# First trip of the two-buffer loops written out ahead of the loop by a shared helper, in the routing prologue and both expert phases

A Trainium2 kernel in raw Bass, reviewed for correctness before it was run.

## The reference

~~~python
import numpy as np
import jax
import jax.numpy as jnp
def _softmax(x, axis=-1):
    return jax.nn.softmax(x, axis=axis)
def _gelu(x):
    return jax.nn.gelu(x, approximate=True)
def _silu(x):
    return jax.nn.silu(x)
def _sigmoid(x):
    return jax.nn.sigmoid(x)
def _layernorm(x, axis=-1, eps=1e-05):
    m = jnp.mean(x, axis=axis, keepdims=True)
    v = jnp.var(x, axis=axis, keepdims=True)
    return (x - m) / jnp.sqrt(v + eps)
def _scatter_add(tgt, idx, src, axis=0):
    return tgt.at[idx].add(src)
def _segment_sum(src, seg, n):
    return jax.ops.segment_sum(src, seg, n)
kernel_name = 'mk_macaron_d1_jaxref_r8_fdc081'
def setup_inputs(seed: int=0):
    np.random.seed(seed)
    _w = jnp.asarray
    def _L0_attn_setup():
        import jax, jax.numpy as jnp
        import numpy as np
        EMBED_DIM = 128
        NUM_HEADS = 16
        HEAD_DIM = EMBED_DIM // NUM_HEADS
        MASKED = True
        key = jax.random.key(seed)
        ks = jax.random.split(key, 9)
        B, S, E = (4, 256, EMBED_DIM)
        sc = 1.0 / np.sqrt(E)
        return {'x': jax.random.normal(ks[0], (B, S, E), jnp.float32), 'wq': jax.random.normal(ks[1], (E, E), jnp.float32) * sc, 'bq': jax.random.normal(ks[2], (E,), jnp.float32) * 0.02, 'wk': jax.random.normal(ks[3], (E, E), jnp.float32) * sc, 'bk': jax.random.normal(ks[4], (E,), jnp.float32) * 0.02, 'wv': jax.random.normal(ks[5], (E, E), jnp.float32) * sc, 'bv': jax.random.normal(ks[6], (E,), jnp.float32) * 0.02, 'wo': jax.random.normal(ks[7], (E, E), jnp.float32) * sc, 'bo': jax.random.normal(ks[8], (E,), jnp.float32) * 0.02}
    _L0_attn_in = _L0_attn_setup()
    def _L0_ffn_setup():
        import jax, jax.numpy as jnp
        import numpy as np
        N_EXP = 8
        TOP_K = 2
        CAPACITY_FACTOR = 1.25
        key = jax.random.key(seed)
        ks = jax.random.split(key, 5)
        B, T, D = (4, 128, 128)
        H = 4 * D
        E = N_EXP
        x = jax.random.normal(ks[0], (B, T, D), jnp.float32)
        gate_w = jax.random.normal(ks[1], (D, E), jnp.float32) * 0.02
        c_fc = jax.random.normal(ks[2], (E, D, H), jnp.float32) * 0.02
        fc_bias = jnp.zeros((E, 1, H), jnp.float32)
        c_proj = jax.random.normal(ks[3], (E, H, D), jnp.float32) * 0.02
        proj_bias = jnp.zeros((E, 1, D), jnp.float32)
        return dict(x=x, gate_w=gate_w, c_fc=c_fc, fc_bias=fc_bias, c_proj=c_proj, proj_bias=proj_bias)
    _L0_ffn_in = _L0_ffn_setup()
    _d = {'L0_attn_x': _L0_attn_in['x'], 'L0_attn_wq': _L0_attn_in['wq'], 'L0_attn_bq': _L0_attn_in['bq'], 'L0_attn_wk': _L0_attn_in['wk'], 'L0_attn_bk': _L0_attn_in['bk'], 'L0_attn_wv': _L0_attn_in['wv'], 'L0_attn_bv': _L0_attn_in['bv'], 'L0_attn_wo': _L0_attn_in['wo'], 'L0_attn_bo': _L0_attn_in['bo'], 'L0_ffn_gate_w': _L0_ffn_in['gate_w'], 'L0_ffn_c_fc': _L0_ffn_in['c_fc'], 'L0_ffn_fc_bias': _L0_ffn_in['fc_bias'], 'L0_ffn_c_proj': _L0_ffn_in['c_proj'], 'L0_ffn_proj_bias': _L0_ffn_in['proj_bias']}
    _x0 = _d['L0_attn_x']
    _d['L0_attn_x'] = jax.random.normal(jax.random.fold_in(jax.random.key(seed), 1), (4, 1024, 128), dtype=_x0.dtype)
    del _x0
    return _d
def reference(L0_attn_x, L0_attn_wq, L0_attn_bq, L0_attn_wk, L0_attn_bk, L0_attn_wv, L0_attn_bv, L0_attn_wo, L0_attn_bo, L0_ffn_gate_w, L0_ffn_c_fc, L0_ffn_fc_bias, L0_ffn_c_proj, L0_ffn_proj_bias):
    def _L0_attn_ref(x, wq, bq, wk, bk, wv, bv, wo, bo):
        import jax, jax.numpy as jnp
        import numpy as np
        EMBED_DIM = 128
        NUM_HEADS = 16
        HEAD_DIM = EMBED_DIM // NUM_HEADS
        MASKED = True
        B, S, E = x.shape
        H, Dh = (NUM_HEADS, HEAD_DIM)
        def split(t):
            return t.reshape(B, S, H, Dh).transpose(0, 2, 1, 3)
        q = split(x @ wq.T + bq)
        k = split(x @ wk.T + bk)
        v = split(x @ wv.T + bv)
        scale = Dh ** 0.5
        scores = jnp.einsum('bhsd,bhtd->bhst', q, k) / scale
        if MASKED:
            causal = jnp.tril(jnp.ones((S, S), dtype=bool))
            scores = jnp.where(causal, scores, -jnp.inf)
        weights = jax.nn.softmax(scores, axis=-1)
        ctx = jnp.einsum('bhst,bhtd->bhsd', weights, v)
        ctx = ctx.transpose(0, 2, 1, 3).reshape(B, S, E)
        return ctx @ wo.T + bo
    def _L0_ffn_ref(x, gate_w, c_fc, fc_bias, c_proj, proj_bias):
        import jax, jax.numpy as jnp
        import numpy as np
        N_EXP = 8
        TOP_K = 2
        CAPACITY_FACTOR = 1.25
        B, T, D = x.shape
        n = B * T
        E, k = (N_EXP, TOP_K)
        cap = int(CAPACITY_FACTOR * n * k / E)
        xt = x.reshape(n, D)
        logits = xt @ gate_w
        top_logits, top_idx = jax.lax.top_k(logits, k)
        masked = jnp.full_like(logits, -jnp.inf)
        masked = masked.at[jnp.arange(n)[:, None], top_idx].set(top_logits)
        router_probs = jax.nn.softmax(masked, axis=-1)
        exp_mask = jax.nn.one_hot(top_idx, E, dtype=jnp.int32)
        exp_mask = jnp.transpose(exp_mask, (1, 0, 2))
        exp_rank = jnp.cumsum(exp_mask.reshape(k * n, E), axis=0) - 1
        exp_rank = exp_rank.reshape(k, n, E)
        exp_mask = exp_mask * (exp_rank < cap).astype(jnp.int32)
        used_capacity = jnp.sum(exp_mask, axis=(0, 1))
        exp_rank = jnp.sum(exp_mask * exp_rank, axis=-1)
        exp_weights = exp_mask.astype(x.dtype) * router_probs[None]
        rank_oh = jax.nn.one_hot(exp_rank, cap, dtype=x.dtype)
        cb_weight = jnp.einsum('kne,knc->nec', exp_weights, rank_oh)
        sec_mask = (cb_weight != 0).astype(x.dtype)
        exp_batches = jnp.einsum('nec,nd->ecd', sec_mask, xt)
        h = jnp.einsum('ecd,edh->ech', exp_batches, c_fc) + fc_bias
        h = jax.nn.gelu(h, approximate=False)
        exp_out = jnp.einsum('ech,ehd->ecd', h, c_proj) + proj_bias
        out = jnp.einsum('nec,ecd->nd', cb_weight, exp_out)
        return out.reshape(B, T, D)
    x = L0_attn_x
    x = x + 0.5 * _L0_ffn_ref(_layernorm(x, axis=-1), L0_ffn_gate_w, L0_ffn_c_fc, L0_ffn_fc_bias, L0_ffn_c_proj, L0_ffn_proj_bias)
    x = x + _L0_attn_ref(_layernorm(x, axis=-1), L0_attn_wq, L0_attn_bq, L0_attn_wk, L0_attn_bk, L0_attn_wv, L0_attn_bv, L0_attn_wo, L0_attn_bo)
    x = x + 0.5 * _L0_ffn_ref(_layernorm(x, axis=-1), L0_ffn_gate_w, L0_ffn_c_fc, L0_ffn_fc_bias, L0_ffn_c_proj, L0_ffn_proj_bias)
    return x
_drawn_inputs = setup_inputs
def setup_inputs(seed=0):
    import zlib
    import numpy as np
    out = dict(_drawn_inputs(seed))
    spreads = {'L0_ffn_fc_bias': (0.0, 0.452), 'L0_ffn_proj_bias': (0.0, 0.1)}
    factors = {'L0_attn_bq': 8.0, 'L0_attn_bk': 8.0, 'L0_attn_bo': 2.694}
    for name, (base, spread) in spreads.items():
        noise = np.random.default_rng([zlib.crc32(name.encode()), seed]).standard_normal(out[name].shape)
        drawn = base * np.exp(spread * noise) if base else spread * noise
        out[name] = jnp.asarray(drawn.astype(out[name].dtype))
    for name, factor in factors.items():
        out[name] = (out[name] * factor).astype(out[name].dtype)
    return out
~~~

## The kernel before

This version passed the check below.

Parts that the change does not touch are left out, as marked.

~~~python
import concourse.bass as bass
from concourse import mybir
from contextlib import ExitStack
def macaron_block_kernel(nc, x, wq, bq, wk, bk, wv, bv, wo, bo, gate_w, c_fc, fc_bias, c_proj, proj_bias, out):
    f32, bf16, i32 = mybir.dt.float32, mybir.dt.bfloat16, mybir.dt.int32
    ALU, ACT, AX = mybir.AluOpType, mybir.ActivationFunctionType, mybir.AxisListType
    P = 128
    B, S, D = x.shape
    N = B * S
    E, _, F = c_fc.shape
    FB = F // P
    T = S // P
    NH, DH = 16, D // 16
    TOPK = 2
    CAP = int(1.25 * N * TOPK / E)
    CT = CAP // P
    EPS = 1e-5
    NEG = -3.0e38
    ROW = D + 4
    C_ID, C_P0, C_P1 = D, D + 1, D + 2
    SKIP = 1.0e6
    HS = 4
    NG = NH // HS
    Q_PART = [0, 0, 0, 1, 1, 2]
    K_PART = [0, 1, 2, 0, 1, 0]
    KS = len(Q_PART) * DH
    HALF = S // 2
    SCALE = float(DH) ** -0.5
    VW = 32
    UNITS = [(1, k) for k in range(T)] + [(0, k) for k in range(T // 2)]
    NU = len(UNITS)
# ... lines 32 to 35 left out
    MASKED = [u for u in range(NU) if UNITS[u][1] * P >= UNITS[u][0] * HALF]
    AUNITS = []
# ... lines 38 to 44 left out
    NA = len(AUNITS)
    A_IN_SLOT = [6, 6, 6, 6, 6, 4, 3, 1, 5, 3, 2, 0]
    assert sum(A_IN_SLOT) == NA and sum(A_IN_SLOT[:6]) >= NA1
    A_FROM = [sum(A_IN_SLOT[:u]) for u in range(NU + 1)]
    U_MA = 8
# ... lines 50 to 72 left out
    PRO = ["x_t0", "x_t1", "q0", "q1", "k0", "k1", "v0", "v1", ("max1", 0)]
    FIRST_USES, MID_USES, LAST_USES = bank_uses(True, False), bank_uses(False, False), bank_uses(False, True)
    TAIL = [("ctx0", NG - 1), "o_t0", "o_t1", "o_p0", "o_p1", "r_t0", "r_t1", "r_lg", "r_rk"]
    TAIL_AT = len(PRO) + len(FIRST_USES) + (B - 2) * len(MID_USES) + len(LAST_USES)
    xf = x.rearrange("b s d -> (b s) d")
    bucket = nc.dram_tensor("bucket", [E * 2 * CAP, ROW], f32, kind="Internal").ap()
    mid = nc.dram_tensor("mid", [N + CAP, D], f32, kind="Internal").ap()
    last = nc.dram_tensor("last", [N + CAP, D], f32, kind="Internal").ap()
    q_stack = nc.dram_tensor("q_stack", [B * NH * KS, S], bf16, kind="Internal").ap()
    k_stack = nc.dram_tensor("k_stack", [B * NH * KS, S], bf16, kind="Internal").ap()
    max_rows = nc.dram_tensor("max_rows", [2 * 3 * HS, HALF], bf16, kind="Internal").ap()
    whole = ExitStack()
    with whole:
        def maker(stack):
            def make(name, shape, dt=f32):
                return stack.enter_context(nc.sbuf_tensor(name, shape, dt))
            return make
        def sem(name):
            return whole.enter_context(nc.semaphore(name))
        sb = maker(whole)
        two_banks = [whole.enter_context(nc.psum_tensor(f"banks{i}", [P, 2, 512], f32)) for i in range(4)]
# ... lines 94 to 141 left out
        row_ix = [sb(f"row_ix{i}", [P, TOPK, T], i32) for i in range(2)]
        scattered = [sem(f"scattered{i}") for i in range(2)]
        r_stat, r_rstd, r_rows, r_hot, r_exp, r_idx, r_chain = (
            sem(n) for n in ("r_stat", "r_rstd", "r_rows", "r_hot", "r_exp", "r_idx", "r_chain"))
        passed = sem("passed")
        def wait(eng, s, n):
            if not (isinstance(n, int) and n <= 0):
                eng.wait_ge(s, n)
        def wait_apart(eng, s, n):
            wait(eng, s, n)
            if not isinstance(n, int):
                eng.sem_inc(passed, 1)
        class Steps:
            def __init__(self, eng, s, base, total):
                self.eng, self.s, self.base, self.total, self.k = eng, s, base, total, 0
            def __call__(self, ins):
                ins.then_inc(self.s, 1)
                self.k += 1
                self.eng.wait_ge(self.s, self.base + self.k)
            def end(self):
                assert self.k == self.total, (self.k, self.total)
        ROUTER_STEPS = 20
        def router_stats(dve, xin, call):
            for t in range(T):
                i = nc.vector.bn_stats(stat[:, t, :], xin[:, t, :])
# ... lines 167 to 171 left out
            dve.wait_ge(r_chain, call * ROUTER_STEPS + 2)
            nc.vector.tensor_scalar(var_e[:], mv[:, :, 1], EPS, None, ALU.add).then_inc(r_stat, 1)
        def router_rstd(pool, call):
            wait_apart(pool, r_stat, call + 1)
            nc.gpsimd.tensor_tensor(rstd[:], var_e[:], half_neg[:], ALU.pow).then_inc(r_rstd, 1)
        def router_norm(dve, xin, call, buf, use):
            dve.wait_ge(r_rstd, call + 1)
            wait(dve, scattered[buf], use * 16 * TOPK * T)
            nc.vector.tensor_copy(rows[buf][:, :, C_ID], tok_id[:])
            for t in range(T):
                i = nc.vector.tensor_scalar(rows[buf][:, t, 0:D], xin[:, t, :], mv[:, t, 0:1], rstd[:, t:t + 1],
                                            ALU.subtract, ALU.mult)
            i.then_inc(r_rows, 1)
        def router_transpose(pe, call, buf, half, tb, full):
            if half == 0:
                pe.wait_ge(r_rows, call + 1)
            for t in range(4):
                i = nc.tensor.transpose(tb[:, t * P:(t + 1) * P], rows[buf][:, 4 * half + t, 0:D], ident[:])
            i.then_inc(full, 1)
        def router_logits(pe, lb, full):
            for t in range(T):
                i = nc.tensor.matmul(lb[:, t * E:(t + 1) * E], xT[:, t * P:(t + 1) * P], gate[:], start=True, stop=True)
            i.then_inc(full, 1)
        def router_top2(dve, lb, call, evac, evac_n):
            step = Steps(dve, r_chain, call * ROUTER_STEPS + 2, ROUTER_STEPS - 2)
            nc.vector.tensor_scalar(tok_id[:], tok_id[:], float(S), None, ALU.add)
# ... lines 198 to 217 left out
        def router_ranks(pe, call, rb, full):
            pe.wait_ge(r_hot, 2 * call + 1)
            W = TOPK * E
# ... lines 221 to 227 left out
        def router_rows(dve, call, buf, rb, evac, step):
            W = TOPK * E
            tk = taken[:].rearrange("p k e -> p (k e)")
            step(nc.vector.tensor_tensor(ranks[:].rearrange("p t k e -> p t (k e)"),
                                         rb[:, 0:T * W].rearrange("p (t w) -> p t w", w=W),
                                         tk[:, None, :].broadcast_to([P, T, W]), ALU.add))
            nc.vector.tensor_tensor(tk, tk, rb[:, T * W:T * W + W], ALU.add).then_inc(evac, 1)
            step(nc.vector.tensor_tensor(ranks[:], ranks[:], hot[:], ALU.mult))
            step(nc.vector.tensor_reduce(rank[:], ranks[:], AX.X, ALU.add))
# ... lines 237 to 245 left out
            nc.vector.tensor_tensor(row_ix[buf][:].rearrange("p k t -> p t k"), place_in[:], slot0[:],
                                    ALU.add).then_inc(r_idx, 1)
            step.end()
        def router_scatter(pool, buf, n):
# ... lines 250 to 253 left out
        def router_windows(dve, s, at):
            nc.vector.tensor_scalar(firsts[:], taken[:, 0, :], float(CAP), None, ALU.min).then_inc(s, 1)
            dve.wait_ge(s, at + 1)
            nc.vector.tensor_tensor(total[:], firsts[:], taken[:, 1, :], ALU.add)
            nc.vector.tensor_tensor(window[:], e_base[:], firsts[:], ALU.subtract)
            nc.vector.tensor_tensor(is_first[:], slot_of[:, None, :].broadcast_to([P, E, CT]),
                                    firsts[:, :, None].broadcast_to([P, E, CT]), ALU.is_lt).then_inc(s, 1)
            dve.wait_ge(s, at + 2)
            nc.vector.tensor_tensor(is_used[:], slot_of[:, None, :].broadcast_to([P, E, CT]),
                                    total[:, :, None].broadcast_to([P, E, CT]), ALU.is_lt).then_inc(s, 1)
        s_in, s_w, s_gate, s_zero, s_fill, s_copy = (sem(n) for n in ("s_in", "s_w", "s_gate", "s_zero", "s_fill", "s_copy"))
        s_iota, s_const, s_cdve, s_wt, s_wev = (sem(n) for n in ("s_iota", "s_const", "s_cdve", "s_wt", "s_wev"))
        r1_ld = [sem(f"r1_ld{i}") for i in range(2)]
        r1_full, r1_evac, win1 = sem("r1_full"), sem("r1_evac"), sem("win1")
        with ExitStack() as part:
            sb1 = maker(part)
            zero = sb1("zero", [P, 2 * CAP // P * ROW])
            wraw = sb1("wraw", [P, 4, P])
            braw = sb1("braw", [E * FB, P])
            xin = [sb1(f"xin{i}", [P, T, D]) for i in range(2)]
            block = part.enter_context(nc.Block())
            NCONST = 9
            @block.sync
            def _(sp):
                with nc.sync.Fori(0, B // 2) as h:
                    for buf in range(2):
                        wait_apart(sp, r_rows, 2 * h)
                        sp.dma_start(xin[buf][:], xf[bass.ds((2 * h + buf) * S, S), :].rearrange("(t p) d -> p t d", p=P)
                                     ).then_inc(r1_ld[buf], 16)
            @block.gpsimd
            def _(pool):
                nc.gpsimd.iota(iota_i[:, 0:CT], pattern=[[P, CT]], base=0, channel_multiplier=1)
                nc.gpsimd.iota(iota_i[:, 32:32 + T], pattern=[[P, T]], base=0, channel_multiplier=1)
                nc.gpsimd.iota(iota_i[:, 48:48 + E], pattern=[[-1, E]], base=E, channel_multiplier=0).then_inc(s_iota, 1)
                wait_apart(pool, s_cdve, 1)
                for tile_ in (ident, identb):
                    nc.gpsimd.affine_select(out=tile_[:], in_=tile_[:], compare_op=ALU.not_equal, fill=1.0, base=0,
                                            pattern=[[-1, P]], channel_multiplier=1).then_inc(s_const, 1)
                nc.gpsimd.affine_select(out=before[:], in_=before[:], compare_op=ALU.is_gt, fill=0.0, base=0,
                                        pattern=[[1, P]], channel_multiplier=-1).then_inc(s_const, 1)
                nc.gpsimd.affine_select(out=causal[:, 512 - P:512], in_=causal[:, 512 - P:512], compare_op=ALU.is_ge,
                                        fill=NEG, base=0, pattern=[[-1, P]], channel_multiplier=1).then_inc(s_const, 1)
                def scatter(call, buf, more):
                    wait_apart(pool, r_idx, call + 1)
                    for n in range(TOPK * T):
                        router_scatter(pool, buf, n)
                        if n == 3 and more:
                            router_rstd(pool, call + 1)
                router_rstd(pool, 0)
                wait_apart(pool, s_fill, 16 * E)
                with nc.gpsimd.Fori(0, B // 2 - 1) as h:
                    scatter(2 * h, 0, True)
                    scatter(2 * h + 1, 1, True)
                scatter(B - 2, 0, True)
                scatter(B - 1, 1, False)
                for buf in range(2):
                    wait_apart(pool, scattered[buf], B // 2 * 16 * TOPK * T)
            @block.vector
            def _(dve):
                nc.vector.memset(ident[:], 0.0)
                nc.vector.memset(identb[:], 0.0)
                nc.vector.memset(before[:], 1.0)
                nc.vector.memset(causal[:], 0.0).then_inc(s_cdve, 1)
                nc.vector.memset(zero[:], 0.0).then_inc(s_zero, 1)
                nc.vector.memset(onesb[:], 1.0)
# ... lines 319 to 324 left out
                nc.vector.memset(sign[:, :, 1], 1.0)
                nc.vector.memset(slot0[:, :, 0], 2.0 * CAP * E + CAP - 1)
                nc.vector.memset(slot0[:, :, 1], 2.0 * CAP * E + CAP)
                dve.wait_ge(s_iota, 1)
                nc.vector.tensor_copy(slot_of[:], iota_i[:, 0:CT])
                nc.vector.tensor_copy(tok_id0[:], iota_i[:, 32:32 + T])
                nc.vector.tensor_copy(tok_id[:], iota_i[:, 32:32 + T])
                nc.vector.tensor_copy(place[:], iota_i[:, None, 48:48 + E].broadcast_to([P, T, E]))
                nc.vector.tensor_scalar(spare[:], iota_i[:, 0:CT], float(N), None, ALU.add)
                nc.vector.tensor_scalar(e_base[:], iota_i[:, 48:48 + E], -2.0 * CAP, 2.0 * CAP * E + CAP, ALU.mult,
                                        ALU.add).then_inc(s_cdve, 1)
                dve.wait_ge(s_cdve, 2)
                with nc.vector.Fori(0, B // 2) as h:
                    for buf in range(2):
                        call = 2 * h + buf
                        dve.wait_ge(r1_ld[buf], 16 * h + 16)
                        router_stats(dve, xin[buf], call)
                        router_norm(dve, xin[buf], call, buf, h)
                        dve.wait_ge(r1_full, 4 * call + 3)
                        step = router_top2(dve, bank[0], call, r1_evac, 4 * call + 3)
                        dve.wait_ge(r1_full, 4 * call + 4)
                        router_rows(dve, call, buf, bank[0], r1_evac, step)
                dve.wait_ge(r_chain, B * ROUTER_STEPS)
                dve.wait_ge(r1_evac, 4 * B)
                router_windows(dve, win1, 0)
                for n, w in enumerate((wqT, wkT, wvT, woT)):
                    dve.wait_ge(s_wt, n + 1)
                    nc.vector.tensor_copy(w[:], bank[1 + n][:, 0:P])
                dve.wait_ge(s_wt, 5)
                nc.vector.tensor_copy(bias_up[:], bank[5][:, 0:E * FB])
            @block.scalar
            def _(act):
                act.dma_start(gate[:], gate_w).then_inc(s_gate, 16)
                act.wait_ge(s_zero, 1)
# ... lines 359 to 367 left out
                act.dma_start(bo_r[:], bo.rearrange("(o n) -> o n", o=1).broadcast_to([P, D])).then_inc(s_w, 16)
                act.dma_start(mid[0:N, :], xf).then_inc(s_copy, 16)
                for dst in (mid, last):
                    act.dma_start(dst[N:N + CAP, :].rearrange("(p r) d -> p (r d)", p=P), zero[:, 0:CT * D]).then_inc(s_copy, 16)
                with nc.scalar.Fori(0, B) as call:
                    for half in range(2):
                        act.wait_ge(r1_full, 4 * call + half + 1)
                        nc.scalar.copy(xT[:, half * 512:half * 512 + 512], bank[0][:]).then_inc(r1_evac, 1)
                    router_exp(act, call)
                act.wait_ge(s_copy, 48)
                act.wait_ge(s_w, 16 * 9)
            @block.tensor
            def _(pe):
                pe.wait_ge(s_const, 4)
                pe.wait_ge(s_gate, 16)
                with nc.tensor.Fori(0, B // 2) as h:
                    for buf in range(2):
                        call = 2 * h + buf
                        for half in range(2):
                            pe.wait_ge(r1_evac, 4 * call + half)
                            router_transpose(pe, call, buf, half, bank[0], r1_full)
                        pe.wait_ge(r1_evac, 4 * call + 2)
                        router_logits(pe, bank[0], r1_full)
                        pe.wait_ge(r1_evac, 4 * call + 3)
                        router_ranks(pe, call, bank[0], r1_full)
                pe.wait_ge(s_w, 16 * 9)
                for n in range(4):
                    nc.tensor.transpose(bank[1 + n][:, 0:P], wraw[:, n, :], ident[:]).then_inc(s_wt, 1)
                nc.tensor.transpose(bank[5][:, 0:E * FB], braw[:], ident[0:E * FB, 0:E * FB]).then_inc(s_wt, 1)
        CHUNKS = [(0, 4), (4, 4), (8, CT - 8)]
        NC = len(CHUNKS)
        EXPERT_STEPS = 7
        def experts(tag, dest, final):
            rows_ld = [sem(f"rows_ld{tag}{i}") for i in range(2)]
            w_ld = [sem(f"w_ld{tag}{i}") for i in range(2)]
            t_full, t_evac, h_full, h_done, y_full, y_done, y_ready, added, e_chain, e_out = (
                sem(f"{n}{tag}") for n in ("t_full", "t_evac", "h_full", "h_done", "y_full", "y_done", "y_ready",
                                           "added", "e_chain", "e_out"))
            with ExitStack() as part:
# ... lines 407 to 422 left out
                def _(sp):
                    def load(h, q):
                        e = 2 * h + q
                        at = nc.sync.value_load(window[0:1, bass.ds(e, 1)], min_val=0, max_val=(2 * E - 1) * CAP)
                        wait_apart(sp, t_full, NC * (e - 1))
                        wait_apart(sp, e_chain, EXPERT_STEPS * (e - 1))
                        sp.dma_start(xb[q][:], bucket[bass.ds(at, CAP), :].rearrange("(t p) c -> p t c", p=P)
                                     ).then_inc(rows_ld[q], 16)
                        wait_apart(sp, y_done, NC * (e - 1))
                        sp.dma_start(wfc[q][:], c_fc.rearrange("e d f -> (e d) f")[bass.ds(e * D, D), :]
                                     ).then_inc(w_ld[q], 16)
                        sp.dma_start(wpj[q][:], c_proj.rearrange("e f d -> (e f) d")[bass.ds(e * F, F), :]
                                     .rearrange("(b p) d -> p b d", p=P)).then_inc(w_ld[q], 16)
                        sp.dma_start(bpj[q][:], proj_bias.rearrange("e o d -> (e o) d")[bass.ds(e, 1), :]
                                     .broadcast_to([P, D])).then_inc(w_ld[q], 16)
                    load(0, 0)
                    load(0, 1)
                    with nc.sync.Fori(1, E // 2) as h:
                        load(h, 0)
                        load(h, 1)
                    if final:
                        wait_apart(sp, added, E * CT * 16)
                        sp.dma_start(out.rearrange("b s d -> (b s) d"), dest[0:N, :]).then_inc(e_out, 16)
                        wait_apart(sp, e_out, 16)
                @block.tensor
                def _(pe):
                    def transposes(e, q, use):
                        pe.wait_ge(rows_ld[q], 16 * use + 16)
                        for g, (t0, n) in enumerate(CHUNKS):
                            wait(pe, t_evac, NC * e + g - 1)
                            for t in range(n):
                                i = nc.tensor.transpose(t_bank[g % 2 if q == 0 else (g + 1) % 2][:, t * P:(t + 1) * P],
                                                        xb[q][:, t0 + t, 0:D], ident[:])
                            i.then_inc(t_full, 1)
                    def up(c, cc, q, e):
                        t0, n = CHUNKS[cc]
                        pe.wait_ge(t_evac, NC * e + cc + 1)
                        for b in range(FB):
                            wait(pe, h_done, FB * (c - 1) + b + 1)
                            nc.tensor.matmul(h_bank[b][:, 0:n * P], wfc[q][:, b * P:(b + 1) * P],
                                             xbT[q][:, t0 * P:(t0 + n) * P], start=True, stop=True).then_inc(h_full, 1)
                    def down(c, cc, q):
                        t0, n = CHUNKS[cc]
                        par = (cc + NC * q) % 2
                        pe.wait_ge(h_done, FB * (c + 1))
                        wait(pe, y_done, c - 1)
                        for t in range(n):
                            for b in range(FB):
# ... lines 471 to 493 left out
                def _(act):
                    def gelus(h, q):
                        e = 2 * h + q
                        for cc, (t0, n) in enumerate(CHUNKS):
                            c = NC * e + cc
                            par = (cc + NC * q) % 2
                            if cc == 0:
                                act.wait_ge(e_chain, EXPERT_STEPS * e + 1)
                            wait(act, y_full, c - 1)
                            for b in range(FB):
                                act.wait_ge(h_full, FB * c + b + 1)
                                nc.scalar.activation(hT[par][:, b, 0:n * P], h_bank[b][:, 0:n * P], ACT.Gelu,
                                                     bias=bfc[q][:, b:b + 1]).then_inc(h_done, 1)
                    gelus(0, 0)
                    gelus(0, 1)
                    with nc.scalar.Fori(1, E // 2) as h:
                        gelus(h, 0)
                        gelus(h, 1)
                @block.vector
                def _(dve):
                    def turned(e, q, g):
                        t0, n = CHUNKS[g]
                        dve.wait_ge(t_full, NC * e + g + 1)
                        if g == 0:
                            wait(dve, y_full, NC * (e - 1))
                        nc.vector.tensor_copy(xbT[q][:, t0 * P:(t0 + n) * P],
                                              t_bank[g % 2 if q == 0 else (g + 1) % 2][:, 0:n * P]).then_inc(t_evac, 1)
                    def numbers(e, q, use):
                        step = Steps(dve, e_chain, e * EXPERT_STEPS, EXPERT_STEPS)
                        wait(dve, h_done, FB * NC * (e - 1))
                        step(nc.vector.tensor_copy(bfc[q][:], bias_up[:, bass.ds(e * FB, FB)]))
                        dve.wait_ge(rows_ld[q], 16 * use + 16)
                        wait(dve, added, 16 * CT * (e - 1))
                        one, used = is_first[:, bass.ds(e, 1), :], is_used[:, bass.ds(e, 1), :]
                        one = one.rearrange("p o t -> p (o t)")
# ... lines 529 to 536 left out
                        step.end()
                    def weighted(e, q, cc):
                        t0, n = CHUNKS[cc]
                        c = NC * e + cc
# ... lines 541 to 543 left out
                        nc.vector.tensor_tensor(y, y_bank[par][:, 0:n * P].rearrange("p (t d) -> p t d", d=D),
                                                bpj[q][:, None, :].broadcast_to([P, n, D]), ALU.add).then_inc(y_done, 1)
                        dve.wait_ge(y_done, c + 1)
                        nc.vector.tensor_tensor(y, y, pw[:, t0:t0 + n, None].broadcast_to([P, n, D]),
                                                ALU.mult).then_inc(y_ready, 1)
                    def expert(e, q, use, more):
                        numbers(e, q, use)
# ... lines 551 to 556 left out
                        weighted(e, q, 2)
                    for g in range(NC):
                        turned(0, 0, g)
                    expert(0, 0, 0, True)
                    expert(1, 1, 0, True)
                    with nc.vector.Fori(1, E // 2 - 1) as h:
                        expert(2 * h, 0, h, True)
                        expert(2 * h + 1, 1, h, True)
                    expert(E - 2, 0, E // 2 - 1, True)
                    expert(E - 1, 1, E // 2 - 1, False)
                @block.gpsimd
                def _(pool):
                    with nc.gpsimd.Fori(0, E // 2) as h:
                        for q in range(2):
                            e = 2 * h + q
                            wait_apart(pool, added, e * CT * 16)
                            for cc, (t0, n) in enumerate(CHUNKS):
                                wait_apart(pool, y_ready, NC * e + cc + 1)
                                for t in range(t0, t0 + n):
                                    nc.gpsimd.indirect_dma_start(
                                        dest[:, :], bass.IndirectOffsetOnAxis(ap=ids[q][:, t:t + 1], axis=0),
                                        ys[q][:, t, :], None, compute_op=ALU.add).then_inc(added, 16)
                    wait_apart(pool, added, E * CT * 16)
        experts(1, mid, False)
        a_full, a_done, masked, pv_done, o_done, c_full, c_evac, parts_ok, v_copied, v_ready = (
            sem(n) for n in ("a_full", "a_done", "masked", "pv_done", "o_done", "c_full", "c_evac", "parts_ok",
                             "v_copied", "v_ready"))
        st_full = [sem(f"st_full{i}") for i in range(2)]
        exp_done = [sem(f"exp_done{i}") for i in range(2)]
        qa_ld = [sem(f"qa_ld{i}") for i in range(2)]
        qb_ld = [sem(f"qb_ld{i}") for i in range(2)]
        kp_ld = [sem(f"kp_ld{i}") for i in range(NG)]
        max_ld = [[sem(f"max_ld{hf}{i}") for i in range(2)] for hf in range(2)]
        max_st, x1_ld, x2_ld, x2_st, x2_bias, stack_st = (
# ... lines 591 to 595 left out
        with ExitStack() as part:
# ... lines 597 to 621 left out
            MR = 3 * HS * T // 2
# ... lines 623 to 641 left out
            tail_at = {name: TAIL_AT + i for i, name in enumerate(TAIL)}
            def sweep(eng, step):
                for g in range(NG):
                    step(Batch(0, "first"), g)
# ... lines 646 to 651 left out
            LOADS = 2 * 16
            STORES = 2 * (KS // DH) * 16
            @block.sync
            def _(sp):
# ... lines 656 to 664 left out
                def step(bt, g):
# ... lines 666 to 673 left out
                    if g == 0:
# ... lines 675 to 678 left out
                        if not bt.first:
                            wait_apart(sp, r_rows, B + b - 1)
                            wait_apart(sp, x2_st, 16 * (b - 1))
                            sp.dma_start(x2[:], mid[bass.ds((b - 1) * S, S), :].rearrange("(t p) d -> p t d", p=P)
# ... lines 683 to 714 left out
                def store_x2(at, b):
                    wait_apart(sp, c_evac, at["o_p1"] + 1)
                    sp.dma_start(last[bass.ds(b * S, S), :].rearrange("(t p) d -> p t d", p=P), x2[:]).then_inc(x2_st, 16)
                sp.dma_start(x1[:], mid[0:S, :].rearrange("(t p) d -> p t d", p=P)).then_inc(x1_ld, 16)
                store_stacks(0)
# ... lines 720 to 728 left out
                b = B - 1
                wait_apart(sp, r_rows, B + b)
                wait_apart(sp, x2_st, 16 * b)
                sp.dma_start(x2[:], mid[b * S:(b + 1) * S, :].rearrange("(t p) d -> p t d", p=P)).then_inc(x2_ld, 16)
# ... lines 733 to 735 left out
            def _(pe):
                def score(par, g, b, n, u, pair):
                    hf, kb = UNITS[u]
                    q0, w = unit_queries(u)
                    wait(pe, exp_done[pair], NU * n + u)
                    for s in range(2):
                        i = nc.tensor.matmul(two[pair][:, s, 0:w], kp[g][:, pair, kb * P:(kb + 1) * P],
                                             qb[par][:, 2 * pair + s, q0:q0 + w], start=True, stop=True)
                    i.then_inc(st_full[pair], 1)
                def maxima(n, g, b, a0, a1):
                    par = g % 2
                    for a in range(a0, a1):
                        h, qt, k0, w, diag = AUNITS[a]
                        if a == 0:
                            pe.wait_ge(qa_ld[par], LOADS * uses_of(b, g))
                            pe.wait_ge(kp_ld[g], LOADS * (b + 1))
                        wait(pe, a_done, NA * n + a - 1)
                        nc.tensor.matmul(a_bank[a % 2][:, 0:w], qa[par][:, h, qt * P:(qt + 1) * P],
                                         kp[g][:, h // 2, k0:k0 + w], start=True, stop=True).then_inc(a_full, 1)
                def uses_of(b, g):
                    return 2 * b + g // 2 + 1
                def values(par, n, u):
                    hf, kb = UNITS[u]
                    q0, w = unit_queries(u)
                    if u in (0, T):
                        wait(pe, o_done, 2 * n + u // T)
                        if u == 0:
                            pe.wait_ge(v_copied, n + 1)
# ... lines 764 to 772 left out
                def bank_free(use):
                    wait(pe, c_evac, use)
                def max_rows_of(use, n, hf):
                    bank_free(use)
# ... lines 777 to 787 left out
                def project(use, w, half):
                    bank_free(use)
                    nc.tensor.matmul(c_bank, w[:], xnT[:, half * 512:half * 512 + 512], start=True,
                                     stop=True).then_inc(c_full, 1)
                def by_token(use, srcT, w, half):
                    bank_free(use)
# ... lines 794 to 871 left out
            def _(act):
                def take(use, dst, src=None):
                    act.wait_ge(c_full, use + 1)
                    nc.scalar.copy(dst, c_bank if src is None else src).then_inc(c_evac, 1)
                def take_max(use, k, hf):
                    wait(act, max_st, 16 * k)
                    take(use, m_rows[hf][:], m_bank[0:MR, 0:P])
                def take_o(n, hf, read):
                    act.wait_ge(pv_done, NU * n + (T if hf else NU))
                    wait(act, c_full, read)
                    nc.scalar.copy(o_sb[:, hf * HALF:(hf + 1) * HALF], o_bank).then_inc(o_done, 1)
                def first_part(use, b, which, half):
                    act.wait_ge(c_full, use + 1)
                    if half == 0:
                        wait(act, stack_st, STORES * b)
                    nc.scalar.activation(parts[which][0][:, half * 512:half * 512 + 512], c_bank, ACT.Identity,
                                         bias=(bq_c, bk_c)[which][:]).then_inc(part_one, 1)
# ... lines 889 to 898 left out
                def step(bt, g):
# ... lines 900 to 902 left out
                    for u in range(NU):
                        q0, w = unit_queries(u)
                        for pair in range(2):
                            if pair == 0:
                                wait(act, pv_done, NU * n + u - 2)
                            act.wait_ge(st_full[pair], NU * n + u + 1)
                            nc.scalar.activation(pt[u % 3][:, 2 * pair:2 * pair + 2, 0:w], two[pair][:, :, 0:w], ACT.Exp,
# ... lines 910 to 937 left out
            def _(dve):
                def reduce(n, a0, a1):
                    for a in range(a0, a1):
                        h, qt, k0, w, diag = AUNITS[a]
                        if a == 0:
                            wait(dve, parts_ok, 2 * n)
                        (wait_apart if diag else wait)(dve, a_full, NA * n + a + 1)
                        if diag:
                            i = nc.vector.tensor_tensor_reduce(out=dump[:, a % 4, 0:w], in0=a_bank[a % 2][:, 0:w],
# ... lines 947 to 957 left out
                def context(use, n, g, hf):
# ... lines 959 to 962 left out
                    nc.vector.tensor_tensor(
                        ctx[:, 4 * hf:4 * hf + 4, g * HS * DH:(g + 1) * HS * DH].rearrange("p t (h d) -> p t h d", h=HS),
                        v[:, :, :, 0:DH], recip[:, :, :, None].broadcast_to([P, 4, HS, DH]), ALU.mult).then_inc(c_evac, 1)
                def stats(b):
                    dve.wait_ge(x1_ld, 16 * (b + 1))
# ... lines 968 to 974 left out
                    dve.wait_ge(n_chain, 2 * b + 2)
                    nc.vector.tensor_scalar(n_var[:], n_mv[:, :, 1], EPS, None, ALU.add).then_inc(n_stat, 1)
                def norm(b):
                    dve.wait_ge(n_rstd, b + 1)
# ... lines 979 to 982 left out
                def remainder(use, b, which, half):
                    k = 4 * b + 2 * which + half
                    dve.wait_ge(part_one, k + 1)
                    wait(dve, split_ok, k - 1)
                    nc.vector.scalar_tensor_tensor(rest[:, half, :], c_bank, (bq_c, bk_c)[which][:],
                                                   parts[which][0][:, half * 512:half * 512 + 512],
                                                   ALU.add, ALU.subtract).then_inc(c_evac, 1)
                def norm_task(at, name, b):
                    half = int(name[-1])
                    if name[0] in "qk":
                        remainder(at[name], b, "qk".index(name[0]), half)
                    elif name[0] == "v":
                        dve.wait_ge(c_full, at[name] + 1)
                        nc.vector.tensor_tensor(
                            v_all[:, bass.ds(b * T + 4 * half, 4), :, 0:DH],
                            c_bank.rearrange("p (t h d) -> p t h d", t=4, d=DH),
                            bv_r[:].rearrange("p (h d) -> p h d", d=DH)[:, None, :, :].broadcast_to([P, 4, NH, DH]),
                            ALU.add).then_inc(c_evac, 1)
                def add_out(at, name, b):
                    half = int(name[-1])
                    dve.wait_ge(c_full, at[name] + 1)
                    dve.wait_ge(x2_bias, b + 1)
                    v = x2[:, 4 * half:4 * half + 4, :]
                    nc.vector.tensor_tensor(v, c_bank.rearrange("p (t d) -> p t d", t=4), v, ALU.add).then_inc(c_evac, 1)
                held = {}
                def out_task(at, name, b):
# ... lines 1009 to 1074 left out
            def _(pool):
                PART_STEPS = 4
                def split_max(n, hf, k, used):
# ... lines 1078 to 1093 left out
                    step(nc.gpsimd.tensor_copy(mp[:, 1], m_neg[:]))
                    nc.gpsimd.tensor_tensor(mp[:, 2], m_neg[:], mp[:, 1], ALU.subtract).then_inc(parts_ok, 1)
                def split(use, b, which, half):
                    k = 4 * b + 2 * which + half
# ... lines 1098 to 1170 left out
_INS = ["L0_attn_x", "L0_attn_wq", "L0_attn_bq", "L0_attn_wk", "L0_attn_bk", "L0_attn_wv", "L0_attn_bv", "L0_attn_wo",
        "L0_attn_bo", "L0_ffn_gate_w", "L0_ffn_c_fc", "L0_ffn_fc_bias", "L0_ffn_c_proj", "L0_ffn_proj_bias"]
_OUTS = [((4, 1024, 128), "float32")]
def kernel(**inputs):
# ... lines 1175 to 1180 left out
    for name in _INS:
        a = _np.ascontiguousarray(inputs[name])
        arrays[f"in_{name}_dram"] = a
        args.append(nc.dram_tensor(f"in_{name}_dram", a.shape, _mybir.dt.from_np(a.dtype), kind="ExternalInput").ap())
    for i, (shape, dtype) in enumerate(_OUTS):
        dt = _mybir.dt.from_np(_np.dtype(dtype))
        args.append(nc.dram_tensor(f"out_{i}_dram", shape, dt, kind="ExternalOutput").ap())
# ... lines 1188 to 1192 left out
~~~

## The change

The change writes out the first trip of each two-buffer loop as straight code, with constant semaphore targets and addresses, and leaves the remaining trips in a register loop. A helper, `pairs(eng, count, body)`, issues `body(0, 0)` and `body(0, 1)` and then loops from 1. It serves the routing loads, the vector and tensor routing, the expert loads, the gelus and the scatter-add of expert rows. On the first trip no registers have to be computed from the loop value, and waits whose target is zero disappear. The routing scatter on GpSimd is peeled by hand because its last pair was already apart.

~~~diff
--- before.py
+++ after.py
@@ -150,8 +150,14 @@
         def wait_apart(eng, s, n):
             wait(eng, s, n)
             if not isinstance(n, int):
                 eng.sem_inc(passed, 1)
+        def pairs(eng, count, body):
+            body(0, 0)
+            body(0, 1)
+            with eng.Fori(1, count) as h:
+                body(h, 0)
+                body(h, 1)
         class Steps:
             def __init__(self, eng, s, base, total):
                 self.eng, self.s, self.base, self.total, self.k = eng, s, base, total, 0
             def __call__(self, ins):
@@ -274,13 +280,13 @@
             block = part.enter_context(nc.Block())
             NCONST = 9
             @block.sync
             def _(sp):
-                with nc.sync.Fori(0, B // 2) as h:
-                    for buf in range(2):
-                        wait_apart(sp, r_rows, 2 * h)
-                        sp.dma_start(xin[buf][:], xf[bass.ds((2 * h + buf) * S, S), :].rearrange("(t p) d -> p t d", p=P)
-                                     ).then_inc(r1_ld[buf], 16)
+                def load(h, buf):
+                    wait_apart(sp, r_rows, 2 * h)
+                    sp.dma_start(xin[buf][:], xf[bass.ds((2 * h + buf) * S, S), :].rearrange("(t p) d -> p t d", p=P)
+                                 ).then_inc(r1_ld[buf], 16)
+                pairs(nc.sync, B // 2, load)
             @block.gpsimd
             def _(pool):
                 nc.gpsimd.iota(iota_i[:, 0:CT], pattern=[[P, CT]], base=0, channel_multiplier=1)
                 nc.gpsimd.iota(iota_i[:, 32:32 + T], pattern=[[P, T]], base=0, channel_multiplier=1)
@@ -300,11 +306,14 @@
                         if n == 3 and more:
                             router_rstd(pool, call + 1)
                 router_rstd(pool, 0)
                 wait_apart(pool, s_fill, 16 * E)
-                with nc.gpsimd.Fori(0, B // 2 - 1) as h:
-                    scatter(2 * h, 0, True)
-                    scatter(2 * h + 1, 1, True)
+                scatter(0, 0, True)
+                scatter(1, 1, True)
+                if B > 4:
+                    with nc.gpsimd.Fori(1, B // 2 - 1) as h:
+                        scatter(2 * h, 0, True)
+                        scatter(2 * h + 1, 1, True)
                 scatter(B - 2, 0, True)
                 scatter(B - 1, 1, False)
                 for buf in range(2):
                     wait_apart(pool, scattered[buf], B // 2 * 16 * TOPK * T)
@@ -333,18 +342,18 @@
                 nc.vector.tensor_scalar(spare[:], iota_i[:, 0:CT], float(N), None, ALU.add)
                 nc.vector.tensor_scalar(e_base[:], iota_i[:, 48:48 + E], -2.0 * CAP, 2.0 * CAP * E + CAP, ALU.mult,
                                         ALU.add).then_inc(s_cdve, 1)
                 dve.wait_ge(s_cdve, 2)
-                with nc.vector.Fori(0, B // 2) as h:
-                    for buf in range(2):
-                        call = 2 * h + buf
-                        dve.wait_ge(r1_ld[buf], 16 * h + 16)
-                        router_stats(dve, xin[buf], call)
-                        router_norm(dve, xin[buf], call, buf, h)
-                        dve.wait_ge(r1_full, 4 * call + 3)
-                        step = router_top2(dve, bank[0], call, r1_evac, 4 * call + 3)
-                        dve.wait_ge(r1_full, 4 * call + 4)
-                        router_rows(dve, call, buf, bank[0], r1_evac, step)
+                def route(h, buf):
+                    call = 2 * h + buf
+                    dve.wait_ge(r1_ld[buf], 16 * h + 16)
+                    router_stats(dve, xin[buf], call)
+                    router_norm(dve, xin[buf], call, buf, h)
+                    dve.wait_ge(r1_full, 4 * call + 3)
+                    step = router_top2(dve, bank[0], call, r1_evac, 4 * call + 3)
+                    dve.wait_ge(r1_full, 4 * call + 4)
+                    router_rows(dve, call, buf, bank[0], r1_evac, step)
+                pairs(nc.vector, B // 2, route)
                 dve.wait_ge(r_chain, B * ROUTER_STEPS)
                 dve.wait_ge(r1_evac, 4 * B)
                 router_windows(dve, win1, 0)
                 for n, w in enumerate((wqT, wkT, wvT, woT)):
@@ -379,18 +388,18 @@
             @block.tensor
             def _(pe):
                 pe.wait_ge(s_const, 4)
                 pe.wait_ge(s_gate, 16)
-                with nc.tensor.Fori(0, B // 2) as h:
-                    for buf in range(2):
-                        call = 2 * h + buf
-                        for half in range(2):
-                            pe.wait_ge(r1_evac, 4 * call + half)
-                            router_transpose(pe, call, buf, half, bank[0], r1_full)
-                        pe.wait_ge(r1_evac, 4 * call + 2)
-                        router_logits(pe, bank[0], r1_full)
-                        pe.wait_ge(r1_evac, 4 * call + 3)
-                        router_ranks(pe, call, bank[0], r1_full)
+                def route(h, buf):
+                    call = 2 * h + buf
+                    for half in range(2):
+                        wait(pe, r1_evac, 4 * call + half)
+                        router_transpose(pe, call, buf, half, bank[0], r1_full)
+                    wait(pe, r1_evac, 4 * call + 2)
+                    router_logits(pe, bank[0], r1_full)
+                    wait(pe, r1_evac, 4 * call + 3)
+                    router_ranks(pe, call, bank[0], r1_full)
+                pairs(nc.tensor, B // 2, route)
                 pe.wait_ge(s_w, 16 * 9)
                 for n in range(4):
                     nc.tensor.transpose(bank[1 + n][:, 0:P], wraw[:, n, :], ident[:]).then_inc(s_wt, 1)
                 nc.tensor.transpose(bank[5][:, 0:E * FB], braw[:], ident[0:E * FB, 0:E * FB]).then_inc(s_wt, 1)
@@ -434,13 +443,9 @@
                         sp.dma_start(wpj[q][:], c_proj.rearrange("e f d -> (e f) d")[bass.ds(e * F, F), :]
                                      .rearrange("(b p) d -> p b d", p=P)).then_inc(w_ld[q], 16)
                         sp.dma_start(bpj[q][:], proj_bias.rearrange("e o d -> (e o) d")[bass.ds(e, 1), :]
                                      .broadcast_to([P, D])).then_inc(w_ld[q], 16)
-                    load(0, 0)
-                    load(0, 1)
-                    with nc.sync.Fori(1, E // 2) as h:
-                        load(h, 0)
-                        load(h, 1)
+                    pairs(nc.sync, E // 2, load)
                     if final:
                         wait_apart(sp, added, E * CT * 16)
                         sp.dma_start(out.rearrange("b s d -> (b s) d"), dest[0:N, :]).then_inc(e_out, 16)
                         wait_apart(sp, e_out, 16)
@@ -503,13 +508,9 @@
                             for b in range(FB):
                                 act.wait_ge(h_full, FB * c + b + 1)
                                 nc.scalar.activation(hT[par][:, b, 0:n * P], h_bank[b][:, 0:n * P], ACT.Gelu,
                                                      bias=bfc[q][:, b:b + 1]).then_inc(h_done, 1)
-                    gelus(0, 0)
-                    gelus(0, 1)
-                    with nc.scalar.Fori(1, E // 2) as h:
-                        gelus(h, 0)
-                        gelus(h, 1)
+                    pairs(nc.scalar, E // 2, gelus)
                 @block.vector
                 def _(dve):
                     def turned(e, q, g):
                         t0, n = CHUNKS[g]
@@ -565,18 +566,18 @@
                     expert(E - 2, 0, E // 2 - 1, True)
                     expert(E - 1, 1, E // 2 - 1, False)
                 @block.gpsimd
                 def _(pool):
-                    with nc.gpsimd.Fori(0, E // 2) as h:
-                        for q in range(2):
-                            e = 2 * h + q
-                            wait_apart(pool, added, e * CT * 16)
-                            for cc, (t0, n) in enumerate(CHUNKS):
-                                wait_apart(pool, y_ready, NC * e + cc + 1)
-                                for t in range(t0, t0 + n):
-                                    nc.gpsimd.indirect_dma_start(
-                                        dest[:, :], bass.IndirectOffsetOnAxis(ap=ids[q][:, t:t + 1], axis=0),
-                                        ys[q][:, t, :], None, compute_op=ALU.add).then_inc(added, 16)
+                    def send(h, q):
+                        e = 2 * h + q
+                        wait_apart(pool, added, e * CT * 16)
+                        for cc, (t0, n) in enumerate(CHUNKS):
+                            wait_apart(pool, y_ready, NC * e + cc + 1)
+                            for t in range(t0, t0 + n):
+                                nc.gpsimd.indirect_dma_start(
+                                    dest[:, :], bass.IndirectOffsetOnAxis(ap=ids[q][:, t:t + 1], axis=0),
+                                    ys[q][:, t, :], None, compute_op=ALU.add).then_inc(added, 16)
+                    pairs(nc.gpsimd, E // 2, send)
                     wait_apart(pool, added, E * CT * 16)
         experts(1, mid, False)
         a_full, a_done, masked, pv_done, o_done, c_full, c_evac, parts_ok, v_copied, v_ready = (
             sem(n) for n in ("a_full", "a_done", "masked", "pv_done", "o_done", "c_full", "c_evac", "parts_ok",
~~~

## The check

The check is the build for the chip, then a run in the instruction-level simulator with its race detector on. The run must end, and the outputs must be finite and agree with the reference within bounds. The ways it can end:

A. it passes
B. a data race: two accesses to the same memory (SBUF, PSUM or DRAM) that nothing orders, a PSUM bank conflict among them
C. a semaphore race: a wait that different increments can meet, or an increment or clear that is not ordered with a wait and can change what the wait sees
D. deadlock or hang: instructions wait on each other for ever, whether the build finds the cycle, the simulator stops, or the run times out
E. NaN or inf turns up in an output or on the way
F. wrong values: finite, but they differ from the reference by more than the check allows
G. a read of memory that was never written or still holds another tile's data, or an access out of bounds
H. the build refuses the kernel: no space, an operand or instruction that the hardware rules do not allow, or a check of the builder such as low-precision accumulation
I. the chip stops the program with an error

## The review, before the run

The sizes are B=4, S=1024, T=8, E=8, CAP=1280, CT=10 and NC=3. The change should leave every engine's order of work as it was. The questions are trip counts, waits that vanish, and waits that turn from register to constant.

**Trip counts.**
- `pairs(..., B // 2, ...)` gives calls 0 and 1, then `Fori(1, 2)` gives 2 and 3.
- `pairs(..., E // 2, ...)` gives experts 0 and 1, then `Fori(1, 4)` gives 2 to 7.
- GpSimd scatter runs calls 0 and 1, skips the loop because `if B > 4` is false, then runs `scatter(B - 2, 0, True)` and `scatter(B - 1, 1, False)`. That is four calls with the same `more` flags as before, and the guard avoids an empty `Fori(1, 1)`.
- One-trip loops were already built (`Fori(0, 1)` on GpSimd), and so were loops starting at 1 (`Fori(1, E // 2)`).

**Waits that vanish.** `wait` drops an integer target of 0 or less.
- SP `r_rows` at h=0 guards the first fill of `xin`, which nothing has read.
- Vector `scattered[buf]` at use 0 guards the first write of `rows[buf]`, before any scatter.
- Tensor `wait(pe, r1_evac, 4 * call + half)` at call 0, half 0 guards the first use of `bank[0]`. The transposes still wait on `r_rows`.
- GpSimd `added` at e=0 has no earlier scatter-add in its phase.
- Each of these was a wait for at least zero, so it ordered nothing before either.

**Routing buffers.**
- `xin[buf]`: the second load waits for `r_rows` of 2, after both norms. Vector waits for 16, then 32, on a semaphore per buffer.
- `rows[buf]`: the third call waits for `scattered[buf]` of 256, which is 16 scatters of 16 each. Scatter 2 cannot start before `r_idx` of 3, so nothing later can fill that count.
- `bank[0]`: four `r1_evac` increments per call. Tensor waits for 0, 1, 2, 3, then 4, 5, 6, 7. Replacing `pe.wait_ge` by `wait` loses only the zero, since any other target still emits a wait.
- `router_rstd`: `r_stat` is waited at 1, 2, 3 and 4, in the same places. Vector cannot wait for an rstd that comes later than before.
- `r_chain`: 20 per call. `Steps` takes an integer base as readily as a register one, and the closing wait for 80 is unchanged.

**Expert scatter-add.** `send(0, 1)` waits for `added` of 160, which is all ten DMAs of expert 0. Accumulations of different experts stay apart. `y_ready` targets are 1 to 3, 4 to 6, and then register values, three per expert. `ids[q]` and `ys[q]` are reused under the same vector waits on `added`. The last wait, 1280, matches 8 × 160. SP `load` and scalar `gelus` generate exactly the old sequence.

**Register waits turned constant.** `wait_apart` adds `sem_inc(passed, 1)` only after a register wait, so the peeled copies of a register wait lose that separator. Nothing shown waits on `passed`. Constant waits straight before an SP DMA exist in the x2 load at `b = B - 1`, two in a row. A constant wait straight before a GpSimd indirect DMA exists in `scatter(B - 2, ...)`. Two constant waits in a row on GpSimd before a DMA (`added` then `y_ready`) are new, but each still has to be met before the DMA issues.

**Addresses and names.** `bass.ds(0, S)` with an integer is the form `load(0, 0)` already used. The looped offset reaches at most 3072, and 3072 + 1024 = 4096 is the row count. `load`, `route` and `send` are local to their blocks, and `pairs` is defined before its first use.

**Numerics.** No operand, dtype or accumulation order changes. `tok_id` still advances by S once per call.

**Least trust.** The router helpers have omitted lines that now receive the integer 0 for `call` for the first time. A raw `wait_ge` with target `2 * call` there would become a constant zero. All visible targets have a positive offset or go through `wait`. The scalar `router_exp` keeps its register loop.

Chances: A 93%, B 1.5%, C 1%, D 1.5%, E 0.3%, F 0.7%, G 0.3%, H 1.5%, I 0.2%.

Forecast: A

## The result

The version passed the check.

## Which parts matter

Each of these was run through the same check:

- the change without its part at lines 278 to 282 (from `with nc.sync.Fori(0, B // 2) as h:`) of the kernel before: passed the check
- the change without its part at lines 304 to 346 (from `with nc.gpsimd.Fori(0, B // 2 - 1) as h:`) of the kernel before: passed the check
- the change without its part at lines 507 to 578 (from `gelus(0, 0)`) of the kernel before: passed the check

## Why

The change moves the first trip of five loops (the routing loads, the GpSimd scatter, the vector routing, the tensor routing and `send`) out of the register loop and leaves every engine's order of work as it was. The expert loads and the gelus were already peeled by hand, and only take the helper's form. It holds because the trips still add up, and because each wait that disappears was for zero.

**Trip counts.** B is 4 and E is 8.
- `pairs` issues `body(0, 0)` and `body(0, 1)`, then `eng.Fori(1, count)`. Routing gets calls 0, 1 and then 2, 3. The experts get 0, 1 and then 2 to 7.
- Had the helper's loop started at 0, `send` would have issued experts 0 and 1 twice. The closing wait counts only `E * CT * 16`, which is 1280 or 8 × 160. Not run.
- The GpSimd scatter is peeled by hand, because its last pair was already written apart. With B at 4, `if B > 4:` leaves calls 0, 1, 2, 3.
- Without that guard the loop is `Fori(1, 1)`. If that ran once, `scatter(3, 1, True)` would ask `router_rstd` for call 4, which waits for `r_stat` of 5. The vector routing in this block raises `r_stat` once per call, four times, so GpSimd would hang. What the builder does with an empty range is not run.

**Vanished waits.** `wait` emits nothing for an integer of 0 or less.
- It drops `r_rows` before the first `xin` loads, `scattered[buf]` before the first `rows[buf]` writes, `r1_evac` before the first transposes, and `added` before expert 0.
- None of these has an earlier user to wait for.
- The tensor body also changes `pe.wait_ge` to `wait`; otherwise call 0 would carry a constant wait for zero. Whether the builder accepts one is not run.

**Buffers on the second trip.**
- `xin[buf]` is refilled after `wait_apart(sp, r_rows, 2 * h)` with h of 1. Both norms have then read their buffers, and vector has already passed both waits for 16 on `r1_ld`. No later load can meet an earlier wait.
- `rows[buf]` is rewritten after `scattered[buf]` reaches 256, that is 16 DMAs of 16. Scatter 2 needs `r_idx` of 3, which comes after that rewrite, so it cannot fill the count.
- `bank[0]` is handed back to tensor by `r1_evac`. The targets are 0, 1, 2, 3, then 4, 5, 6, 7 for calls 0 and 1, now constants, with the 0 dropped.

**The scatter-add.** A slip here can lose data, because a token can have two experts, and both then add to its row of `dest`. `wait_apart(pool, added, e * CT * 16)` in `send` keeps expert 1 behind 160, all ten DMAs of expert 0. The Trainium skill's page on DMA bandwidth and descriptors says an accumulating DMA loses a write that lands between its read and its write. If the peeled `send(0, 1)` had been treated as a first trip with no wait, the two experts' adds could overlap. Not run.

**The runs.** The whole change passed. In three separate runs it also passed with the routing loads back in a full loop, with the GpSimd scatter and the vector routing back in loops from 0, and with `send` back in a full loop and the gelus back in their earlier hand-written peel, which issues the same sequence. In this kernel a peeled engine and a looped engine could therefore be mixed in those places, as equal counts on each semaphore predict.

**What is not settled.** No failing version is shown, so no single wait is proved necessary. The tensor routing and the expert loads were not left out separately. Nothing shows whether the peeling saves time.

## On a chip

The peeled copies of a register wait lose the `eng.sem_inc(passed, 1)` that `wait_apart` puts only after such a wait; nothing shown says what that increment protects on a chip, so a chip run would have to show that constant waits do not need it. The scatter-adds into `dest` also rest on the full `added` count landing before the next expert starts, which the Trainium skill's DMA page gives as the ordering to rely on.

## The review in hindsight

The forecast of A was right. The deciding step was to list the waits that `wait` now drops and find that each "was a wait for at least zero, so it ordered nothing before either". The counts then covered the waits that must stay: `r_rows` of 2 for `xin`, `scattered[buf]` of 256 for `rows`, and 160 on `added` for expert 1.

The review was also right to treat the loss of the `passed` increment as a separate question. It looked for constant waits before DMAs elsewhere in the kernel, and said that two in a row on GpSimd were new.

The place it trusted least was the omitted helper lines receiving the integer 0 for `call`. They gave no trouble in the full run. No real flaw stands out.

## What to carry to other kernels

When the first trip of a loop is peeled, count the trips on every engine that shares its semaphores, including any trip already split off at the end and the case where the remaining loop is empty. List each wait whose target becomes the constant 0 and check that it has no earlier user of the buffer left to wait for. Then check that the second peeled body keeps its wait: here `send(0, 1)` must still wait for 160 on `added`, because accumulating DMAs to the same rows need the earlier ones' full semaphore count.
